# A change to a kernel

A Trainium2 kernel in raw Bass. Each change is traced through the code before it is run; then its result is given, and at the end why.

## The inputs

From the reference program:

~~~python
kernel_name = 'mk_seq_preln_d1_jaxref_r8_d4a0fb'
~~~

The reference program's inputs, by name, type and shape:

~~~text
L0_attn_x: float32 [2, 1024, 128]
L0_attn_Wq: float32 [512, 128]
L0_attn_Wk: float32 [512, 128]
L0_attn_Wv: float32 [1024, 128]
L0_attn_Wg: float32 [1024, 128]
L0_attn_Wo: float32 [128, 1024]
L0_attn_gn_weight: float32 [1024]
L0_attn_gn_bias: float32 [1024]
L0_ffn_centroids: float32 [8, 128]
L0_ffn_ln_g: float32 [8, 128]
L0_ffn_ln_b: float32 [8, 128]
L0_ffn_W1: float32 [8, 128, 512]
L0_ffn_b1: float32 [8, 512]
L0_ffn_W2: float32 [8, 512, 128]
L0_ffn_b2: float32 [8, 128]
~~~

## The kernel

This version passes the check below. Parts that the changes do not touch are left out, as marked.

~~~python
from contextlib import ExitStack
import numpy as np
import concourse.bass as bass
from concourse import mybir
F32 = mybir.dt.float32
F32R = mybir.dt.float32r
I32 = mybir.dt.int32
U32 = mybir.dt.uint32
ALU = mybir.AluOpType
ACT = mybir.ActivationFunctionType
AX = mybir.AxisListType
ds = bass.ds
P = 128
B, T, HID = 2, 1024, 128
H, D, V = 8, 64, 128
NC = T // P
HP = H // 2
E, F = 8, 512
FC = F // P
EPS = 1e-5
NTOK = B * T
NT = NTOK // P
SLOTS = NT + E - 1
SLOTW = SLOTS + 1
QT = NT
RING = 4
LEAD = RING + 1
LAG = LEAD + 1
_at = 0
def _col(n):
    global _at
    _at += n
    return slice(_at - n, _at)
C_ID = _col(P)
C_COS = _col(NC * D)
C_SIN = _col(NC * D)
C_GV = _col(H)
C_EPS = _col(H)
C_GCV = _col(HP * V)
C_MASK = _col(H * P)
C_PART = _col(1)
C_PAD = _col(1)
C_TRI = _col(P)
C_IOTA = _col(P)
C_SLOT = _col(SLOTW)
C_FIRST = _col(E)
C_STEP = _col(NT)
C_TOK = _col(NT)
C_ONES = _col(P)
C_ALL = _at
def constants():
# ... lines 52 to 56 left out
    cos = np.concatenate([np.cos(ang), np.cos(ang)], 1)
    sin = np.concatenate([-np.sin(ang), np.sin(ang)], 1)
    c[:, C_COS] = cos.reshape(NC, P, D).transpose(1, 0, 2).reshape(P, -1)
    c[:, C_SIN] = sin.reshape(NC, P, D).transpose(1, 0, 2).reshape(P, -1)
    gamma = 1.0 - 2.0 ** (-5.0 - np.arange(H, dtype=np.float64))
    c[:, C_GV] = gamma[None, :] ** (P - i)[:, None]
    c[:, C_EPS] = D * EPS * gamma[None, :] ** (-2.0 * i)[:, None]
    for half in range(2):
        c[half * D:(half + 1) * D, C_GCV] = np.repeat(gamma[half::2] ** P, V)
    causal = (i[None, :] >= i[:, None]).astype(np.float64)
    order = [2 * p + half for half in range(2) for p in range(HP)]
    c[:, C_MASK] = (causal[:, None, :] * gamma[order][None, :, None] ** -i[:, None, None].astype(np.float64)).reshape(P, -1)
    c[:, C_TRI] = i[:, None] < i[None, :]
    c[:, C_IOTA] = i
    c[:, C_PART] = i[:, None]
# ... lines 72 to 79 left out
def preln_retention_moe_kernel(nc, x_in, wqkvg_in, wo_in, gn_in, cen_in, lng_in, lnb_in,
                               w1_in, b1_in, w2_in, b2_in, const_in, out):
    ctx = ExitStack()
    with ctx:
        def sb(name, shape, dt=F32):
            return ctx.enter_context(nc.sbuf_tensor(name, shape, dt))
        def sem(name):
            return ctx.enter_context(nc.semaphore(name))
        payload = nc.dram_tensor("payload", (NTOK, 2 * HID), F32, kind="Internal").ap()
        cst = sb("cst", [P, C_ALL])
# ... lines 90 to 102 left out
        xn = sb("xn", [P, B, HID])
        xT_hi = sb("xT_hi", [P, B, P], F32R)
        xT_lo = sb("xT_lo", [P, B, P], F32R)
        rot = sb("rot", [P, 4, 512])
        rot_sin = sb("rot_sin", [P, 2, 512])
        kg = sb("kg", [P, B, 512])
        v_sb = sb("v_sb", [P, B, H * V])
        qkT = sb("qkT", [P, 4, 512])
        prob = sb("prob", [P, B, 2, 512])
        state = sb("state", [P, B, HP * V])
# ... lines 113 to 130 left out
        ve_u, rs_u, mean_u, nb_u = [small[:, 158 + 16 * k:174 + 16 * k].rearrange("p (b h) -> p b h", b=B) for k in range(4)]
        tmp_u = [small[:, 222 + 8 * k:230 + 8 * k] for k in range(3)]
        bankA, bankB, bankC, bankD = [ctx.enter_context(nc.psum_tensor(f"bank{c}", [P, 512], F32)) for c in "ABCD"]
        ring = [bankA, bankD, bankB, bankC]
        bankU = [[ctx.enter_context(nc.psum_tensor(f"bankU{b}{par}", [P, 512], F32)) for par in range(2)] for b in range(B)]
        route = sb("route", [P, 128])
        best, first, rank, tile_f, row_f = [route[:, 2 * k:2 * k + 2] for k in range(5)]
        eq, chosen, before, placed = [route[:, 16 + 16 * k:32 + 16 * k].rearrange("p (b e) -> p b e", b=B) for k in range(4)]
# ... lines 139 to 150 left out
        table = sb("table", [P, SLOTW + LAG, 2], U32)
# ... lines 152 to 157 left out
        resid = sgf[:, 1536:2048].rearrange("p (r n) -> p r n", r=RING)
        exT = sgf[:, 2048:2048 + 2 * P].rearrange("p (a t) -> p a t", a=2)
        hidT = sgf[:, 2560:3584].rearrange("p (a c t) -> p a c t", a=2, c=FC)
        w1_cur = sb("w1_cur", [P, 2, F])
        w2_cur = sb("w2_cur", [P, RING, F])
        b1_cur = sb("b1_cur", [P, RING, FC])
        ident = cst[:, C_ID]
        cos_t = cst[:, C_COS].rearrange("p (n d) -> p n d", d=D)
        sin_t = cst[:, C_SIN].rearrange("p (n d) -> p n d", d=D)
        mask_t = cst[:, C_MASK].rearrange("p (a n) -> p a n", a=2)
        x_in_sem = [sem(f"x_in_sem{i}") for i in range(2)]
        id_in = sem("id_in")
        c_in = [sem(f"c_in{i}") for i in range(2)]
        w_in = [sem(f"w_in{i}") for i in range(3)]
        small_in = sem("small_in")
        wo_in_sem = sem("wo_in_sem")
# ... lines 174 to 181 left out
        qk_mm, rot_mul, rot_add = sem("qk_mm"), sem("rot_mul"), sem("rot_add")
        v_mm, v_done = sem("v_mm"), sem("v_done")
        qkT_mm, qkT_done = sem("qkT_mm"), sem("qkT_done")
        sc_mm, sc_done = sem("sc_mm"), sem("sc_done")
        u_mm, u_var, u_rstd, z_done = sem("u_mm"), sem("u_var"), sem("u_rstd"), sem("z_done")
        kg_done, decayed, st_mm, st_done = sem("kg_done"), sem("decayed"), sem("st_mm"), sem("st_done")
        zT_mm, za_done, y_done, y_dve = sem("zT_mm"), sem("za_done"), sem("y_done"), sem("y_dve")
        wo_mm, x2_done = sem("wo_mm"), sem("x2_done")
        z_var, z_rstd, z_nb, z2_done, rn_done, rs_done = (sem(n) for n in ("z_var", "z_rstd", "z_nb", "z2_done", "rn_done", "rs_done"))
# ... lines 191 to 204 left out
        block = ctx.enter_context(nc.Block())
        @block.sync
        def _(sp):
            x_rows = x_in.rearrange("b (n p) d -> p b n d", p=P)
            for b in range(B):
                sp.dma_start(x_all[:, b, 0:2, :], x_rows[:, b, 0:2, :]).then_inc(x_in_sem[0], 16)
            sp.dma_start(cst[:, C_ID], const_in[:, C_ID]).then_inc(id_in, 16)
            for i in range(3):
                sp.dma_start(w_raw[:, 1024 * i:1024 * i + 1024], wqkvg_in[:, 1024 * i:1024 * i + 1024]).then_inc(w_in[i], 16)
            sp.dma_start(cst[:, P:C_GCV.start], const_in[:, P:C_GCV.start]).then_inc(c_in[0], 16)
            for b in range(B):
                sp.dma_start(x_all[:, b, 2:NC, :], x_rows[:, b, 2:NC, :]).then_inc(x_in_sem[1], 16)
            sp.dma_start(cst[:, C_GCV.start:C_ALL], const_in[:, C_GCV.start:C_ALL]).then_inc(c_in[1], 16)
            sp.dma_start(gn[:, :, :], gn_in).then_inc(small_in, 16)
            sp.dma_start(cen[:, :], cen_in).then_inc(small_in, 16)
            sp.dma_start(lng[:, :], lng_in).then_inc(small_in, 16)
            sp.dma_start(lnb[:, :], lnb_in).then_inc(small_in, 16)
            sp.dma_start(wo[:, :, :], wo_in).then_inc(wo_in_sem, 16)
            sp.dma_start(w1[:, :], w1_in).then_inc(w1_in_sem, 16)
            sp.dma_start(w2[:, :, :, :], w2_in).then_inc(w2_in_sem, 16)
            sp.dma_start(b1[:, :], b1_in).then_inc(b_in[0], 16)
            sp.dma_start(b2_rep[:, :], b2_in.partition_broadcast(P)).then_inc(b_in[1], 16)
            def store_rows(n):
                sp.wait_ge(rn_done, n)
                sp.wait_ge(rs_done, n)
                sp.dma_start(payload.rearrange("(b n p) c -> p b n c", b=B, p=P)[:, :, ds(n - 1, 1), :]
                             .rearrange("p b a c -> p b (a c)"), rows[:, :, :]).then_inc(pay_out, 16)
            with sp.Fori(1, NC + 1) as n:
                store_rows(n)
        @block.gpsimd
        def _(pool):
            chain = {"base": 0, "n": 0}
            def link(ins):
                chain["n"] += 1
                ins.then_inc(pool_chain, 1)
                pool.wait_ge(pool_chain, chain["base"] + chain["n"])
# ... lines 241 to 244 left out
            def rstd(out_ap, in_ap):
                return pool.tensor_tensor(out_ap, in_ap, half_row[:, 0:in_ap.shape[1]], ALU.pow)
            def rstd_heads(n, b):
                pool.wait_ge(u_var, 2 * n + b + 1)
                link(rstd(rs_u[:, b, :], ve_u[:, b, :]))
                pool.tensor_tensor(nb_u[:, b, :], mean_u[:, b, :], rs_u[:, b, :], ALU.mult).then_inc(u_rstd, 1)
            def decay_state(n, b):
                pool.wait_ge(u_mm, 2 * n + b + 1)
                pool.tensor_tensor(state[:, b, :], state[:, b, :], cst[:, C_GCV], ALU.mult).then_inc(decayed, 1)
            def rotate(n, i):
                pool.wait_ge(rot_mul, 4 * n + i + 1)
                pool.tensor_tensor(rot[:, i, :], rot[:, i, :], rot_sin[:, i % 2, :], ALU.add).then_inc(rot_add, 1)
            def gate(n, j):
                pool.wait_ge(za_done, 4 * n + j + 1)
                y = yT[:, 2 * j:2 * j + 2, :].rearrange("p h n -> p (h n)")
                pool.tensor_tensor(y, y, sg[:, ds(n % 2, 1), 2 * j:2 * j + 2, :].rearrange("p a h n -> p (a h n)"),
                                   ALU.mult).then_inc(y_done, 1)
            def weigh_keys(n, b):
                pool.wait_ge(rot_add, 4 * n + 2 * b + 2)
                pool.tensor_tensor(kg[:, b, :].rearrange("p (h d) -> p h d", h=H),
                                   rot[:, 2 * b + 1, :].rearrange("p (h d) -> p h d", h=H),
                                   cst[:, C_GV].unsqueeze(2).broadcast_to([P, H, D]), ALU.mult).then_inc(kg_done, 1)
            def step(n, prev2, prev, cur, next1, next2):
                if prev:
                    gate(n - 1, 0)
                if next1:
                    for i in range(4):
                        rotate(n + 1, i)
                if prev:
                    if cur:
                        gate(n - 1, 1)
                    gate(n - 1, 2)
                    if cur:
                        gate(n - 1, 3)
                if cur:
                    rstd_heads(n, 0)
                    if prev and next1:
                        decay_state(n, 0)
                        decay_state(n, 1)
                    rstd_heads(n, 1)
                if prev:
                    pool.wait_ge(z_var, n)
                    rstd(rs_z, tmp_z[2]).then_inc(z_rstd, 1)
                    pool.wait_ge(z_rstd, 2 * n - 1)
                    link(pool.tensor_tensor(pool_z, rs_z, rs_z, ALU.mult))
                    link(pool.tensor_tensor(pool_z, pool_z, var_z, ALU.mult))
                    link(pool.tensor_tensor(pool_z, pool_z, eps_x[:, 0:B], ALU.add))
                    rstd(rs2_z, pool_z).then_inc(z_rstd, 1)
                    if prev2:
                        pool.wait_ge(pay_out, 16 * n - 16)
                    pool.wait_ge(z2_done, n)
                    pool.tensor_tensor(rows[:, :, 0:HID], x2[:, :, :], z2[:, :, :], ALU.add).then_inc(rs_done, 1)
                if next2:
                    for b in range(B):
                        pool.wait_ge(st_mm, 2 * n + b + 1)
                        weigh_keys(n + 1, b)
            def rstd_x(i, c):
                pool.wait_ge(x_var, i + 1)
                link(rstd(rs_x[:, c], ve_x[:, c]))
                pool.tensor_tensor(nb_x[:, c], mean_x[:, c], rs_x[:, c], ALU.mult).then_inc(x_nb, 1)
            rstd_x(0, slice(0, 2 * B))
            for i in range(4):
                rotate(0, i)
            for b in range(B):
                weigh_keys(0, b)
            rstd_x(1, slice(2 * B, NT))
            step(0, False, False, True, True, True)
            step(1, False, True, True, True, True)
# ... lines 313 to 323 left out
            def place(t, slot):
                pool.tensor_tensor(at[:, slot, :], table[:, ds(t, 1), :].rearrange("p a w -> p (a w)"), zero_u[:, :],
                                   ALU.add).then_inc(row_placed, 1)
            def gather(j, slot):
                pool.indirect_dma_start(out=erow[:, j, :], out_offset=None, in_=payload,
                                        in_offset=bass.IndirectOffsetOnAxis(ap=at[:, slot, 1:2], axis=0),
                                        bounds_check=last_token, oob_is_err=False).then_inc(e_in[j], 16)
            def scatter(j):
                pool.indirect_dma_start(out=out.rearrange("b t d -> (b t) d"), in_=eout[:, j, :], in_offset=None,
                                        out_offset=bass.IndirectOffsetOnAxis(ap=at[:, (j + 1) % RING, 0:1], axis=0),
                                        bounds_check=last_token, oob_is_err=False).then_inc(e_out[j], 16)
# ... lines 335 to 388 left out
            def x_high(n):
                act.wait_ge(xT_mm, n + 1)
                act.activation(xT_hi[:, :, :].rearrange("p b t -> p (b t)"), bankU[0][1][:, 0:B * P], ACT.Copy).then_inc(xT_hi_done, 1)
# ... lines 392 to 410 left out
            def copy_z2(n, bank):
                act.wait_ge(z2T_mm, n + 1)
                act.activation(z2T[:, :, :].rearrange("p b t -> p (b t)"), bank[:, 0:B * P], ACT.Copy).then_inc(z2T_done, 1)
            def copy_logits(n, bank):
                act.wait_ge(lg_mm, n + 1)
                act.activation(logit[:, :, :].rearrange("p b e -> p (b e)"), bank[:, 256:256 + B * E], ACT.Copy).then_inc(lg_done, 1)
            def copy_v(n):
                for i in range(4):
                    act.wait_ge(v_mm, 4 * n + i + 1)
                    act.activation(v_sb[:, i // 2, 512 * (i % 2):512 * (i % 2) + 512], ring[i][:, :], ACT.Copy).then_inc(v_done, 1)
            def copy_qk(n):
                for i in range(4):
                    act.wait_ge(qkT_mm, 4 * n + i + 1)
                    act.activation(qkT[:, i, :], ring[i][:, :], ACT.Copy).then_inc(qkT_done, 1)
            def step(n, prev2, prev, cur, next1, next2):
                if prev:
                    for j in range(4):
                        weigh_heads(n - 1, j)
                        if j == 1 and not cur:
                            copy_logits(n - 2, bankB)
                if next1:
                    open_gate(n + 1, prev)
                if next2:
                    normalise_x(n + 2)
                if cur:
                    normalise_heads(n, 0)
                if next1:
                    copy_v(n + 1)
                if prev and next1:
                    copy_z2(n - 1, bankU[0][0])
                if next2:
                    x_high(n + 2)
                if next1:
                    copy_qk(n + 1)
                if prev and next1:
                    copy_logits(n - 1, bankU[0][0])
                if cur:
                    normalise_heads(n, 1)
                if not next1:
                    copy_z2(n - 1, bankB)
                if not cur:
                    copy_logits(n - 1, bankB)
# ... lines 453 to 496 left out
        def _(pe):
# ... lines 498 to 501 left out
            def x_turn(n):
                pe.wait_ge(xn_done, n + 1)
                for b in range(B):
                    mm = pe.transpose(bankU[0][1][:, b * P:(b + 1) * P], xn[:, b, :], ident)
                mm.then_inc(xT_mm, 1)
            def project_qk(n, free, values):
                pe.wait_ge(xT_lo_done, n + 1)
                for i in range(4):
                    pe.wait_ge(free, values[i])
                    s = slice(1024 + 512 * (i % 2), 1536 + 512 * (i % 2))
                    split3(ring[i][:, :], xT_hi[:, i // 2, :], xT_lo[:, i // 2, :], w_hi[:, s], w_lo[:, s]).then_inc(qk_mm, 1)
# ... lines 513 to 524 left out
            def project_v(n, prev3, prev2, prev):
                for i in range(4):
                    if not prev:
                        pe.wait_ge(rot_mul, 4 * n + i + 1)
                    elif i == 0:
                        if prev2:
                            pe.wait_ge(x2_done, n - 1)
                        else:
                            pe.wait_ge(sg_done, 4 * n + 1)
                    elif i >= 2:
                        pe.wait_ge(st_done, 2 * n - 3 + i)
                    elif prev3:
                        pe.wait_ge(ids_add, n - 2)
                    else:
                        pe.wait_ge(sg_done, 4 * n + 2)
                    s = slice(2048 + 512 * (i % 2), 2560 + 512 * (i % 2))
                    split3(ring[i][:, :], xT_hi[:, i // 2, :], xT_lo[:, i // 2, :], w_hi[:, s], w_lo[:, s]).then_inc(v_mm, 1)
            def turn_z(n, logits_read, has_x):
                pe.wait_ge(z_done, 2 * n + 2)
                for j in range(4):
                    if j == 0 and logits_read is not None:
                        pe.wait_ge(lg_done, logits_read)
                    if j == 1 and has_x:
                        pe.wait_ge(xT_lo_done, n + 3)
                    for h in (2 * j, 2 * j + 1):
                        for b in range(B):
                            c = (h % 2) * 256 + b * P
                            mm = pe.transpose(bankU[j // 2][j % 2][:, c:c + P], z[:, b, h * V:(h + 1) * V], ident)
                    mm.then_inc(zT_mm, 1)
            def turn_qk(n):
                for i in range(4):
                    pe.wait_ge(rot_add, 4 * n + i + 1)
                    pe.wait_ge(v_done, 4 * n + i + 1)
                    for p in range(HP):
                        mm = pe.transpose(ring[i][:, p * P:(p + 1) * P], rot[:, i, p * P:(p + 1) * P], ident)
                    mm.then_inc(qkT_mm, 1)
            def rank_tokens(n, bank):
                pe.wait_ge(chosen_done, n + 1)
                o = bank[:, 0:B * E]
                pe.matmul(o, cst[:, C_TRI], chosen.rearrange("p b e -> p (b e)"), start=True, stop=False)
                pe.matmul(o, cst[:, C_ONES], before.rearrange("p b e -> p (b e)"), start=False, stop=True).then_inc(rank_mm, 1)
            def spread_tokens(n):
                pe.wait_ge(one_done, n + 1)
# ... lines 568 to 571 left out
            def scores(n, b):
                pe.wait_ge(qkT_done, 4 * n + 2 * b + 2)
                for h in range(H):
                    par, p = h % 2, h // 2
                    q = qkT[par * D:(par + 1) * D, 2 * b, p * P:(p + 1) * P]
                    k = qkT[par * D:(par + 1) * D, 2 * b + 1, p * P:(p + 1) * P]
                    mm = pe.matmul(ring[2 * b + par][:, p * P:(p + 1) * P], k, q, start=True, stop=True)
                    if h >= H - 2:
                        mm.then_inc(sc_mm, 1)
            def project_out_pair(n, j):
                if j % 2 == 0:
                    pe.wait_ge(y_done, 4 * n + j // 2 + 1)
                else:
                    pe.wait_ge(y_dve, j // 2 + 1)
                for h in (2 * j, 2 * j + 1):
                    for b in range(B):
                        mm = pe.matmul([bankC, bankU[0][0]][b][:, 0:HID], yT[:, h, b * P:(b + 1) * P], wo[:, h, :],
                                       start=(h == 0), stop=(h == H - 1))
                return mm
# ... lines 591 to 597 left out
            def retain(n, b, prev):
# ... lines 599 to 608 left out
                for p in range(HP):
                    for par in range(2):
                        h = 2 * p + par
                        mm = pe.matmul(bankU[b][par][:, p * V:(p + 1) * V], prob[:, b, par, p * P:(p + 1) * P],
                                       v_sb[:, b, h * V:(h + 1) * V], start=not prev, stop=True, skip_group_check=True)
                mm.then_inc(u_mm, 1)
            def update_state(n, b):
                pe.wait_ge(kg_done, 2 * n + b + 1)
                pe.wait_ge(sg_done, 4 * n + 7 + b)
                for h in range(H):
                    par, p = h % 2, h // 2
                    mm = pe.matmul([bankB, bankC][b][par * D:(par + 1) * D, p * V:(p + 1) * V],
                                   kg[:, b, h * D:(h + 1) * D], v_sb[:, b, h * V:(h + 1) * V], start=True, stop=True)
                mm.then_inc(st_mm, 1)
            def turn_z2(n, bank):
                pe.wait_ge(z2_done, n + 1)
                for b in range(B):
                    mm = pe.transpose(bank[:, b * P:(b + 1) * P], z2[:, b, :], ident)
                mm.then_inc(z2T_mm, 1)
            def logits(n, bank):
                pe.wait_ge(z2T_done, n + 1)
                for b in range(B):
                    mm = pe.matmul(bank[:, 256 + b * E:256 + (b + 1) * E], z2T[:, b, :], cen[:, :], start=True, stop=True)
                mm.then_inc(lg_mm, 1)
            def step(n, prev2, prev, cur, next1, next2):
                if cur:
                    scores(n, 0)
                    scores(n, 1)
                if next1:
                    project_qk(n + 1, sc_done, [4 * n + i + 1 for i in range(4)])
                if prev:
                    turn_z(n - 1, (n - 1 if cur else n - 2) if prev2 else None, next1)
                if not cur:
                    logits(n - 2, bankB)
                    pe.wait_ge(rank_read, n - 2)
# ... lines 644 to 676 left out
                    project_out_pair(n - 1, 2)
                    project_out_pair(n - 1, 3).then_inc(wo_mm, 1)
                if next1:
                    update_state(n, 0)
                    update_state(n, 1)
                    project_v(n + 1, prev2, prev, True)
                    if prev:
                        pe.wait_ge(z_done, 2 * n + 1)
# ... lines 685 to 695 left out
                    pe.wait_ge(z_done, 2 * n + 1)
                    x_turn(n + 2)
                if next1:
                    turn_qk(n + 1)
                if next1 and prev:
                    logits(n - 1, bankU[0][0])
            pe.wait_ge(id_in, 16)
            x_turn(0)
            pe.wait_ge(w_lo_done, 1)
# ... lines 705 to 707 left out
            pe.wait_ge(w_lo_done, 3)
            project_v(0, False, False, False)
            x_turn(1)
            turn_qk(0)
            step(0, False, False, True, True, True)
            pe.wait_ge(c_in[1], 16)
            pe.wait_ge(small_in, 64)
            pe.wait_ge(wo_in_sem, 16)
            step(1, False, True, True, True, True)
            with pe.Fori(2, NC - 2) as n:
                step(n, True, True, True, True, True)
            step(NC - 2, True, True, True, True, False)
            step(NC - 1, True, True, True, False, False)
            step(NC, True, True, False, False, False)
            pe.wait_ge(chosen_done, NC)
            for i, a in enumerate((before, chosen)):
                mm = pe.matmul(bankC[:, 0:E], cst[:, C_ONES], a[:, B - 1, :], start=(i == 0), stop=(i == 1))
            mm.then_inc(totals_mm, 1)
            pe.wait_ge(x2_done, NC)
            rank_tokens(NC - 1, bankA)
# ... lines 728 to 776 left out
        def _(eng):
            chain = {"base": 0, "n": 0}
            def link(ins):
                chain["n"] += 1
                ins.then_inc(dve, 1)
                eng.wait_ge(dve, chain["base"] + chain["n"])
            def merge_stats(st, mean, tmp):
                eng.tensor_tensor(tmp[0], st[:, :, 1], st[:, :, 4], ALU.subtract)
                eng.tensor_tensor(tmp[1], st[:, :, 2], st[:, :, 5], ALU.add)
                link(eng.tensor_tensor(tmp[2], st[:, :, 1], st[:, :, 4], ALU.add))
                eng.tensor_scalar(mean, tmp[2], -0.5, None, ALU.mult)
                link(eng.tensor_tensor(tmp[0], tmp[0], tmp[0], ALU.mult))
                link(eng.scalar_tensor_tensor(out=tmp[1], in0=tmp[0], scalar=P / 4.0, in1=tmp[1], op0=ALU.mult, op1=ALU.add))
            def x_low(n):
                eng.wait_ge(xT_hi_done, n + 1)
                eng.tensor_tensor(xT_lo[:, :, :].rearrange("p b t -> p (b t)"), bankU[0][1][:, 0:B * P],
                                  xT_hi[:, :, :].rearrange("p b t -> p (b t)").bitcast(F32), ALU.subtract).then_inc(xT_lo_done, 1)
            def rotate(n, i, prev):
                eng.wait_ge(qk_mm, 4 * n + i + 1)
                src = ring[i][:, :].rearrange("p (h d) -> p h d", h=H)
                cos = cos_t[:, ds(n, 1), :].broadcast_to([P, H, D])
                if i % 2 and prev:
                    eng.wait_ge(kg_done, 2 * n - 1 + i // 2)
                eng.tensor_tensor(rot[:, i, :].rearrange("p (h d) -> p h d", h=H), src, cos, ALU.mult)
                if i >= 2:
                    eng.wait_ge(rot_add, 4 * n + i - 1)
                swapped = ring[i][:, :].rearrange("p (h s d) -> p h s d", h=H, s=2)[:, :, ::-1, :]
                sin = sin_t[:, ds(n, 1), :].rearrange("p a (s d) -> p a s d", s=2).broadcast_to([P, H, 2, D // 2])
                eng.tensor_tensor(rot_sin[:, i % 2, :].rearrange("p (h s d) -> p h s d", h=H, s=2), swapped, sin,
                                  ALU.mult).then_inc(rot_mul, 1)
            def head_stats(n, b):
                eng.wait_ge(u_mm, 2 * n + b + 1)
                for h in range(H):
                    ins = eng.bn_stats(st_u[:, b, h, :], bankU[b][h % 2][:, (h // 2) * V:(h // 2 + 1) * V])
                link(ins)
                merge_stats(st_u[:, b, :, :], mean_u[:, b, :], tmp_u)
                eng.scalar_tensor_tensor(out=ve_u[:, b, :], in0=tmp_u[1], scalar=1.0 / V, in1=cst[:, C_EPS],
                                         op0=ALU.mult, op1=ALU.add).then_inc(u_var, 1)
            def gate(n, j):
                eng.wait_ge(za_done, 4 * n + j + 1)
                y = yT[:, 2 * j:2 * j + 2, :].rearrange("p h n -> p (h n)")
                eng.tensor_tensor(y, y, sg[:, n % 2, 2 * j:2 * j + 2, :].rearrange("p h n -> p (h n)"), ALU.mult).then_inc(y_dve, 1)
            def state_add(n, b, has_prev):
                eng.wait_ge(st_mm, 2 * n + b + 1)
                bank = [bankB, bankC][b]
                if has_prev:
                    eng.wait_ge(decayed, 2 * n - 2 + b + 1)
                    ins = eng.tensor_tensor(state[:, b, :], bank[:, :], state[:, b, :], ALU.add)
                else:
                    ins = eng.tensor_copy(state[:, b, :], bank[:, :])
                ins.then_inc(st_done, 1)
            def per_token(ap, n):
                return ap.unsqueeze(2).broadcast_to([P, B, n])
            def place_tokens(n, bank):
                eng.wait_ge(rank_mm, n + 1)
                eng.tensor_tensor(placed, bank[:, 0:B * E].rearrange("p (b e) -> p b e", b=B), chosen,
                                  ALU.mult).then_inc(rank_read, 1)
                eng.wait_ge(rank_read, n + 1)
                link(eng.tensor_reduce(rank, placed, AX.X, ALU.add))
                link(eng.tensor_copy(rank_i[:, 0:2], rank))
                eng.tensor_scalar(rank_i[:, 2:4], rank_i[:, 0:2], 7, None, ALU.logical_shift_right)
                link(eng.tensor_scalar(rank_i[:, 4:6], rank_i[:, 0:2], P - 1, None, ALU.bitwise_and))
                eng.tensor_tensor(placed, chosen, per_token(cst[:, C_TOK][:, ds(n * B, B)], E), ALU.mult)
                link(eng.tensor_copy(route[:, 6:10], rank_i[:, 2:6]))
                link(eng.tensor_tensor(same_tile, cst[:, C_IOTA][:, 0:QT].unsqueeze(1).broadcast_to([P, B, QT]),
                                       per_token(tile_f, QT), ALU.is_equal))
                eng.tensor_tensor(one_row[:, :, :], cst[:, C_IOTA].unsqueeze(1).broadcast_to([P, B, P]), per_token(row_f, P), ALU.is_equal)
                eng.tensor_tensor(one_tile[:, :, :, :], placed.unsqueeze(3).broadcast_to([P, B, E, QT]),
                                  same_tile.unsqueeze(2).broadcast_to([P, B, E, QT]), ALU.mult).then_inc(one_done, 1)
            def add_tokens(n):
                eng.wait_ge(ids_mm, n + 1)
                eng.tensor_tensor(ids[:, :], ids[:, :], bankD[:, 0:P], ALU.add).then_inc(ids_add, 1)
# ... lines 849 to 858 left out
            def step(n, prev2, prev, cur, next1, next2):
                if cur:
                    for i in range(4):
                        eng.wait_ge(sc_mm, 4 * n + i + 1)
                        eng.tensor_tensor(prob[:, i // 2, i % 2, :], ring[i][:, :], mask_t[:, i % 2, :], ALU.mult).then_inc(sc_done, 1)
                if not cur:
                    gate(n - 1, 1)
                if prev2:
                    choose(n - 2)
                if not cur:
                    gate(n - 1, 3)
                if next1:
                    for i in range(4):
                        rotate(n + 1, i, True)
                if prev2 and (next1 or not cur):
                    place_tokens(n - 2, bankA)
                if cur:
                    head_stats(n, 0)
                    head_stats(n, 1)
                if prev2 and next1:
                    add_tokens(n - 2)
                if cur and not next1:
                    place_tokens(n - 2, bankC)
                if prev:
                    eng.wait_ge(wo_mm, n)
                    if cur:
                        eng.tensor_tensor(x2[:, :, :], x_all[:, :, ds(n - 1, 1), :].rearrange("p b a d -> p b (a d)"),
                                          bankA[:, 0:B * HID].rearrange("p (b d) -> p b d", b=B), ALU.add).then_inc(x2_done, 1)
                    else:
                        for b in range(B):
                            ins = eng.tensor_tensor(x2[:, b, :], x_all[:, b, n - 1, :], [bankC, bankU[0][0]][b][:, 0:HID], ALU.add)
                        ins.then_inc(x2_done, 1)
                    eng.wait_ge(x2_done, n)
                    for b in range(B):
                        ins = eng.bn_stats(st_z[:, b, :], x2[:, b, :])
                    link(ins)
                    merge_stats(st_z, mean_z, tmp_z)
                    eng.tensor_scalar(var_z, tmp_z[1], 1.0 / P, None, ALU.mult)
                    eng.tensor_scalar(tmp_z[2], tmp_z[1], 1.0 / P, EPS, ALU.mult, ALU.add).then_inc(z_var, 1)
                if next1:
                    state_add(n, 0, prev)
                    state_add(n, 1, prev)
                if prev:
                    eng.wait_ge(z_rstd, 2 * n - 1)
                    for b in range(B):
                        ins = eng.tensor_scalar(z2[:, b, :], x2[:, b, :], mean_z[:, b:b + 1], rs_z[:, b:b + 1], ALU.add, ALU.mult)
                    ins.then_inc(z2_done, 1)
                    eng.wait_ge(z2_done, n)
                    if prev2:
                        eng.wait_ge(pay_out, 16 * n - 16)
                    eng.wait_ge(z_rstd, 2 * n)
                    for b in range(B):
                        ins = eng.tensor_scalar(rows[:, b, HID:2 * HID], z2[:, b, :], rs2_z[:, b:b + 1], None, ALU.mult)
                    ins.then_inc(rn_done, 1)
                if cur and not next1:
                    add_tokens(n - 2)
                if next2:
                    x_low(n + 2)
            def x_stats(i, n0, n1):
                eng.wait_ge(x_in_sem[i], 16 * B)
                for n in range(n0, n1):
                    for b in range(B):
                        ins = eng.bn_stats(st_x[:, n * B + b, :], x_all[:, b, n, :])
                link(ins)
                c = slice(n0 * B, n1 * B)
                merge_stats(st_x[:, c, :], mean_x[:, c], [t[:, c] for t in tmp_x])
                eng.tensor_scalar(ve_x[:, c], tmp_x[1][:, c], 1.0 / P, EPS, ALU.mult, ALU.add).then_inc(x_var, 1)
# ... lines 926 to 932 left out
                eng.tensor_tensor(w_lo[:, s], w_raw[:, s], w_hi[:, s].bitcast(F32), ALU.subtract).then_inc(w_lo_done, 1)
                if i == 0:
                    x_low(0)
            eng.wait_ge(c_in[0], 16)
            eng.wait_ge(c_in[1], 16)
            for i in range(4):
                rotate(0, i, False)
            x_stats(1, 2, NC)
            x_low(1)
            step(0, False, False, True, True, True)
            step(1, False, True, True, True, True)
            links = 5 + 4 + 2 * 4 + 6
            base = chain["n"]
            with eng.Fori(2, NC - 2) as n:
                chain.update(base=(n - 2) * links + base, n=0)
                step(n, True, True, True, True, True)
                assert chain["n"] == links, chain["n"]
# ... lines 950 to 1001 left out
            def expert(k):
                return eng.value_load(expert_i[0:1, ds(k, 1)], min_val=0, max_val=E - 1)
# ... lines 1004 to 1026 left out
def kernel(L0_attn_x, L0_attn_Wq, L0_attn_Wk, L0_attn_Wv, L0_attn_Wg, L0_attn_Wo, L0_attn_gn_weight, L0_attn_gn_bias,
# ... lines 1028 to 1030 left out
    def a(v):
        return np.asarray(v)
# ... lines 1033 to 1048 left out
    args = [nc.dram_tensor(f"in_{n}", v.shape, mybir.dt.from_np(v.dtype), kind="ExternalInput").ap() for n, v in ins.items()]
    out = nc.dram_tensor("out", (B, T, HID), F32, kind="ExternalOutput").ap()
# ... lines 1051 to 1054 left out
~~~

## The check

Each version is built for the chip and then run in the instruction-level simulator with its race detector on. The run must end, and the outputs must be finite and agree with the reference within bounds. A version can fail by a data race, a semaphore race, a deadlock, NaN or inf, wrong values, a read of memory that it has not written, or a refusal by the build. The simulator fills memory that was never written with NaN and refuses most reads of bytes that still belong to an earlier tile. The race detector takes semaphore waits and drains, with what follows from them, as order. Queue order serves between TensorE's matmuls and transposes, except in the row-tile case below; on another engine it does not order a compute instruction's write after an earlier compute instruction's read, whatever the distance. It also counts as data races, when nothing orders them, two engines on one PSUM bank and 32-partition quadrant, reads included; two matmuls from different row tiles of one tiling mode into one bank and quadrant; and two Pool instructions in which different Q7 cores both read or both write the same 16 partitions, the cores being counted from each operand's start partition. A wait on an engine's compute instruction covers its earlier compute instructions. Most reads of SBUF or PSUM bytes last written under another tensor's name are refused, padding included.

## Change 1, to the kernel above

~~~diff
--- before.py
+++ after.py
@@ -34,10 +34,10 @@
 C_ID = _col(P)
 C_COS = _col(NC * D)
 C_SIN = _col(NC * D)
-C_GV = _col(H)
-C_EPS = _col(H)
-C_GCV = _col(HP * V)
-C_MASK = _col(H * P)
+C_EPS = _col(NC * H)
+C_KCOS = _col(NC * H * D // 2)
+C_KSIN = _col(NC * H * D)
+C_MASK = _col(P)
 C_PART = _col(1)
 C_PAD = _col(1)
 C_TRI = _col(P)
@@ -59,13 +59,13 @@
     c[:, C_COS] = cos.reshape(NC, P, D).transpose(1, 0, 2).reshape(P, -1)
     c[:, C_SIN] = sin.reshape(NC, P, D).transpose(1, 0, 2).reshape(P, -1)
     gamma = 1.0 - 2.0 ** (-5.0 - np.arange(H, dtype=np.float64))
-    c[:, C_GV] = gamma[None, :] ** (P - i)[:, None]
-    c[:, C_EPS] = D * EPS * gamma[None, :] ** (-2.0 * i)[:, None]
-    for half in range(2):
-        c[half * D:(half + 1) * D, C_GCV] = np.repeat(gamma[half::2] ** P, V)
-    causal = (i[None, :] >= i[:, None]).astype(np.float64)
-    order = [2 * p + half for half in range(2) for p in range(HP)]
-    c[:, C_MASK] = (causal[:, None, :] * gamma[order][None, :, None] ** -i[:, None, None].astype(np.float64)).reshape(P, -1)
+    t = np.arange(T, dtype=np.float64) - T // 2
+    rise = (gamma[None, :] ** -t[:, None]).reshape(NC, P, H).transpose(1, 0, 2)
+    c[:, C_EPS] = (D * EPS * rise * rise).reshape(P, -1)
+    for cols, table in ((C_KCOS, cos[:, 0:D // 2]), (C_KSIN, sin)):
+        table = table.astype(np.float64).reshape(NC, P, 1, -1).transpose(1, 0, 2, 3)
+        c[:, cols] = (rise[:, :, :, None] * table).reshape(P, -1)
+    c[:, C_MASK] = i[None, :] >= i[:, None]
     c[:, C_TRI] = i[:, None] < i[None, :]
     c[:, C_IOTA] = i
     c[:, C_PART] = i[:, None]
@@ -103,9 +103,9 @@
         xn = sb("xn", [P, B, HID])
         xT_hi = sb("xT_hi", [P, B, P], F32R)
         xT_lo = sb("xT_lo", [P, B, P], F32R)
-        rot = sb("rot", [P, 4, 512])
+        rot_q = sb("rot_q", [P, B, 512])
+        rot_k = sb("rot_k", [P, 2, B, 512])
         rot_sin = sb("rot_sin", [P, 2, 512])
-        kg = sb("kg", [P, B, 512])
         v_sb = sb("v_sb", [P, B, H * V])
         qkT = sb("qkT", [P, 4, 512])
         prob = sb("prob", [P, B, 2, 512])
@@ -158,15 +158,24 @@
         resid = sgf[:, 1536:2048].rearrange("p (r n) -> p r n", r=RING)
         exT = sgf[:, 2048:2048 + 2 * P].rearrange("p (a t) -> p a t", a=2)
         hidT = sgf[:, 2560:3584].rearrange("p (a c t) -> p a c t", a=2, c=FC)
-        w1_cur = sb("w1_cur", [P, 2, F])
-        w2_cur = sb("w2_cur", [P, RING, F])
+        w1_cur = qkT[:, 0:2, :]
+        w2_cur = v_sb[:, :, :].rearrange("p b (r n) -> p (b r) n", n=F)
         b1_cur = sb("b1_cur", [P, RING, FC])
         ident = cst[:, C_ID]
         cos_t = cst[:, C_COS].rearrange("p (n d) -> p n d", d=D)
         sin_t = cst[:, C_SIN].rearrange("p (n d) -> p n d", d=D)
-        mask_t = cst[:, C_MASK].rearrange("p (a n) -> p a n", a=2)
+        kcos_t = cst[:, C_KCOS].rearrange("p (n h d) -> p n h d", n=NC, h=H)
+        ksin_t = cst[:, C_KSIN].rearrange("p (n m) -> p n m", n=NC)
+        eps_t = cst[:, C_EPS].rearrange("p (n h) -> p n h", n=NC)
+        mask_t = cst[:, C_MASK].unsqueeze(1).broadcast_to([P, HP, P])
+        def rotated(n, i):
+            if i % 2 == 0:
+                return rot_q[:, i // 2, :]
+            return rot_k[:, ds(n % 2, 1), i // 2, :].rearrange("p a m -> p (a m)")
+        def rotated_at(odd, i):
+            return rot_k[:, odd, i // 2, :] if i % 2 else rot_q[:, i // 2, :]
         x_in_sem = [sem(f"x_in_sem{i}") for i in range(2)]
-        id_in = sem("id_in")
+        id_in, k_in = sem("id_in"), sem("k_in")
         c_in = [sem(f"c_in{i}") for i in range(2)]
         w_in = [sem(f"w_in{i}") for i in range(3)]
         small_in = sem("small_in")
@@ -184,7 +193,7 @@
         qkT_mm, qkT_done = sem("qkT_mm"), sem("qkT_done")
         sc_mm, sc_done = sem("sc_mm"), sem("sc_done")
         u_mm, u_var, u_rstd, z_done = sem("u_mm"), sem("u_var"), sem("u_rstd"), sem("z_done")
-        kg_done, decayed, st_mm, st_done = sem("kg_done"), sem("decayed"), sem("st_mm"), sem("st_done")
+        st_mm, st_done = sem("st_mm"), sem("st_done")
         zT_mm, za_done, y_done, y_dve = sem("zT_mm"), sem("za_done"), sem("y_done"), sem("y_dve")
         wo_mm, x2_done = sem("wo_mm"), sem("x2_done")
         z_var, z_rstd, z_nb, z2_done, rn_done, rs_done = (sem(n) for n in ("z_var", "z_rstd", "z_nb", "z2_done", "rn_done", "rs_done"))
@@ -211,15 +220,21 @@
             sp.dma_start(cst[:, C_ID], const_in[:, C_ID]).then_inc(id_in, 16)
             for i in range(3):
                 sp.dma_start(w_raw[:, 1024 * i:1024 * i + 1024], wqkvg_in[:, 1024 * i:1024 * i + 1024]).then_inc(w_in[i], 16)
-            sp.dma_start(cst[:, P:C_GCV.start], const_in[:, P:C_GCV.start]).then_inc(c_in[0], 16)
+            sp.dma_start(cst[:, P:C_KCOS.start], const_in[:, P:C_KCOS.start]).then_inc(c_in[0], 16)
+            for cols in (C_KCOS, C_KSIN):
+                s = slice(cols.start, cols.start + (cols.stop - cols.start) // 4)
+                sp.dma_start(cst[:, s], const_in[:, s]).then_inc(c_in[0], 16)
             for b in range(B):
                 sp.dma_start(x_all[:, b, 2:NC, :], x_rows[:, b, 2:NC, :]).then_inc(x_in_sem[1], 16)
-            sp.dma_start(cst[:, C_GCV.start:C_ALL], const_in[:, C_GCV.start:C_ALL]).then_inc(c_in[1], 16)
+            sp.dma_start(cst[:, C_MASK.start:C_ALL], const_in[:, C_MASK.start:C_ALL]).then_inc(c_in[1], 16)
             sp.dma_start(gn[:, :, :], gn_in).then_inc(small_in, 16)
             sp.dma_start(cen[:, :], cen_in).then_inc(small_in, 16)
             sp.dma_start(lng[:, :], lng_in).then_inc(small_in, 16)
             sp.dma_start(lnb[:, :], lnb_in).then_inc(small_in, 16)
             sp.dma_start(wo[:, :, :], wo_in).then_inc(wo_in_sem, 16)
+            for cols in (C_KCOS, C_KSIN):
+                s = slice(cols.start + (cols.stop - cols.start) // 4, cols.stop)
+                sp.dma_start(cst[:, s], const_in[:, s]).then_inc(k_in, 16)
             sp.dma_start(w1[:, :], w1_in).then_inc(w1_in_sem, 16)
             sp.dma_start(w2[:, :, :, :], w2_in).then_inc(w2_in_sem, 16)
             sp.dma_start(b1[:, :], b1_in).then_inc(b_in[0], 16)
@@ -248,39 +263,28 @@
                 pool.wait_ge(u_var, 2 * n + b + 1)
                 link(rstd(rs_u[:, b, :], ve_u[:, b, :]))
                 pool.tensor_tensor(nb_u[:, b, :], mean_u[:, b, :], rs_u[:, b, :], ALU.mult).then_inc(u_rstd, 1)
-            def decay_state(n, b):
-                pool.wait_ge(u_mm, 2 * n + b + 1)
-                pool.tensor_tensor(state[:, b, :], state[:, b, :], cst[:, C_GCV], ALU.mult).then_inc(decayed, 1)
             def rotate(n, i):
                 pool.wait_ge(rot_mul, 4 * n + i + 1)
-                pool.tensor_tensor(rot[:, i, :], rot[:, i, :], rot_sin[:, i % 2, :], ALU.add).then_inc(rot_add, 1)
+                pool.tensor_tensor(rotated(n, i), rotated(n, i), rot_sin[:, i % 2, :], ALU.add).then_inc(rot_add, 1)
             def gate(n, j):
                 pool.wait_ge(za_done, 4 * n + j + 1)
                 y = yT[:, 2 * j:2 * j + 2, :].rearrange("p h n -> p (h n)")
                 pool.tensor_tensor(y, y, sg[:, ds(n % 2, 1), 2 * j:2 * j + 2, :].rearrange("p a h n -> p (a h n)"),
                                    ALU.mult).then_inc(y_done, 1)
-            def weigh_keys(n, b):
-                pool.wait_ge(rot_add, 4 * n + 2 * b + 2)
-                pool.tensor_tensor(kg[:, b, :].rearrange("p (h d) -> p h d", h=H),
-                                   rot[:, 2 * b + 1, :].rearrange("p (h d) -> p h d", h=H),
-                                   cst[:, C_GV].unsqueeze(2).broadcast_to([P, H, D]), ALU.mult).then_inc(kg_done, 1)
             def step(n, prev2, prev, cur, next1, next2):
                 if prev:
                     gate(n - 1, 0)
+                    if cur:
+                        gate(n - 1, 1)
                 if next1:
                     for i in range(4):
                         rotate(n + 1, i)
                 if prev:
-                    if cur:
-                        gate(n - 1, 1)
                     gate(n - 1, 2)
                     if cur:
                         gate(n - 1, 3)
                 if cur:
                     rstd_heads(n, 0)
-                    if prev and next1:
-                        decay_state(n, 0)
-                        decay_state(n, 1)
                     rstd_heads(n, 1)
                 if prev:
                     pool.wait_ge(z_var, n)
@@ -294,10 +298,6 @@
                         pool.wait_ge(pay_out, 16 * n - 16)
                     pool.wait_ge(z2_done, n)
                     pool.tensor_tensor(rows[:, :, 0:HID], x2[:, :, :], z2[:, :, :], ALU.add).then_inc(rs_done, 1)
-                if next2:
-                    for b in range(B):
-                        pool.wait_ge(st_mm, 2 * n + b + 1)
-                        weigh_keys(n + 1, b)
             def rstd_x(i, c):
                 pool.wait_ge(x_var, i + 1)
                 link(rstd(rs_x[:, c], ve_x[:, c]))
@@ -305,8 +305,6 @@
             rstd_x(0, slice(0, 2 * B))
             for i in range(4):
                 rotate(0, i)
-            for b in range(B):
-                weigh_keys(0, b)
             rstd_x(1, slice(2 * B, NT))
             step(0, False, False, True, True, True)
             step(1, False, True, True, True, True)
@@ -551,12 +549,12 @@
                             c = (h % 2) * 256 + b * P
                             mm = pe.transpose(bankU[j // 2][j % 2][:, c:c + P], z[:, b, h * V:(h + 1) * V], ident)
                     mm.then_inc(zT_mm, 1)
-            def turn_qk(n):
+            def turn_qk(n, odd):
                 for i in range(4):
                     pe.wait_ge(rot_add, 4 * n + i + 1)
                     pe.wait_ge(v_done, 4 * n + i + 1)
                     for p in range(HP):
-                        mm = pe.transpose(ring[i][:, p * P:(p + 1) * P], rot[:, i, p * P:(p + 1) * P], ident)
+                        mm = pe.transpose(ring[i][:, p * P:(p + 1) * P], rotated_at(odd, i)[:, p * P:(p + 1) * P], ident)
                     mm.then_inc(qkT_mm, 1)
             def rank_tokens(n, bank):
                 pe.wait_ge(chosen_done, n + 1)
@@ -612,13 +610,12 @@
                         mm = pe.matmul(bankU[b][par][:, p * V:(p + 1) * V], prob[:, b, par, p * P:(p + 1) * P],
                                        v_sb[:, b, h * V:(h + 1) * V], start=not prev, stop=True, skip_group_check=True)
                 mm.then_inc(u_mm, 1)
-            def update_state(n, b):
-                pe.wait_ge(kg_done, 2 * n + b + 1)
+            def update_state(n, b, odd):
                 pe.wait_ge(sg_done, 4 * n + 7 + b)
                 for h in range(H):
                     par, p = h % 2, h // 2
                     mm = pe.matmul([bankB, bankC][b][par * D:(par + 1) * D, p * V:(p + 1) * V],
-                                   kg[:, b, h * D:(h + 1) * D], v_sb[:, b, h * V:(h + 1) * V], start=True, stop=True)
+                                   rotated_at(odd, 2 * b + 1)[:, h * D:(h + 1) * D], v_sb[:, b, h * V:(h + 1) * V], start=True, stop=True)
                 mm.then_inc(st_mm, 1)
             def turn_z2(n, bank):
                 pe.wait_ge(z2_done, n + 1)
@@ -630,14 +627,14 @@
                 for b in range(B):
                     mm = pe.matmul(bank[:, 256 + b * E:256 + (b + 1) * E], z2T[:, b, :], cen[:, :], start=True, stop=True)
                 mm.then_inc(lg_mm, 1)
-            def step(n, prev2, prev, cur, next1, next2):
+            def step(n, odd, prev2, prev, cur, next1, next2):
                 if cur:
                     scores(n, 0)
                     scores(n, 1)
+                if prev:
+                    turn_z(n - 1, (n - 1 if cur else n - 2) if prev2 else None, next1)
                 if next1:
                     project_qk(n + 1, sc_done, [4 * n + i + 1 for i in range(4)])
-                if prev:
-                    turn_z(n - 1, (n - 1 if cur else n - 2) if prev2 else None, next1)
                 if not cur:
                     logits(n - 2, bankB)
                     pe.wait_ge(rank_read, n - 2)
@@ -677,8 +674,8 @@
                     project_out_pair(n - 1, 2)
                     project_out_pair(n - 1, 3).then_inc(wo_mm, 1)
                 if next1:
-                    update_state(n, 0)
-                    update_state(n, 1)
+                    update_state(n, 0, odd)
+                    update_state(n, 1, odd)
                     project_v(n + 1, prev2, prev, True)
                     if prev:
                         pe.wait_ge(z_done, 2 * n + 1)
@@ -696,7 +693,7 @@
                     pe.wait_ge(z_done, 2 * n + 1)
                     x_turn(n + 2)
                 if next1:
-                    turn_qk(n + 1)
+                    turn_qk(n + 1, 1 - odd)
                 if next1 and prev:
                     logits(n - 1, bankU[0][0])
             pe.wait_ge(id_in, 16)
@@ -708,17 +705,18 @@
             pe.wait_ge(w_lo_done, 3)
             project_v(0, False, False, False)
             x_turn(1)
-            turn_qk(0)
-            step(0, False, False, True, True, True)
+            turn_qk(0, 0)
+            step(0, 0, False, False, True, True, True)
             pe.wait_ge(c_in[1], 16)
             pe.wait_ge(small_in, 64)
             pe.wait_ge(wo_in_sem, 16)
-            step(1, False, True, True, True, True)
-            with pe.Fori(2, NC - 2) as n:
-                step(n, True, True, True, True, True)
-            step(NC - 2, True, True, True, True, False)
-            step(NC - 1, True, True, True, False, False)
-            step(NC, True, True, False, False, False)
+            step(1, 1, False, True, True, True, True)
+            with pe.Fori(1, NC // 2 - 1) as m:
+                for odd in range(2):
+                    step(2 * m + odd, odd, True, True, True, True, True)
+            step(NC - 2, 0, True, True, True, True, False)
+            step(NC - 1, 1, True, True, True, False, False)
+            step(NC, 0, True, True, False, False, False)
             pe.wait_ge(chosen_done, NC)
             for i, a in enumerate((before, chosen)):
                 mm = pe.matmul(bankC[:, 0:E], cst[:, C_ONES], a[:, B - 1, :], start=(i == 0), stop=(i == 1))
@@ -791,18 +789,20 @@
                 eng.wait_ge(xT_hi_done, n + 1)
                 eng.tensor_tensor(xT_lo[:, :, :].rearrange("p b t -> p (b t)"), bankU[0][1][:, 0:B * P],
                                   xT_hi[:, :, :].rearrange("p b t -> p (b t)").bitcast(F32), ALU.subtract).then_inc(xT_lo_done, 1)
-            def rotate(n, i, prev):
+            def rotate(n, i):
                 eng.wait_ge(qk_mm, 4 * n + i + 1)
-                src = ring[i][:, :].rearrange("p (h d) -> p h d", h=H)
-                cos = cos_t[:, ds(n, 1), :].broadcast_to([P, H, D])
-                if i % 2 and prev:
-                    eng.wait_ge(kg_done, 2 * n - 1 + i // 2)
-                eng.tensor_tensor(rot[:, i, :].rearrange("p (h d) -> p h d", h=H), src, cos, ALU.mult)
+                src = ring[i][:, :].rearrange("p (h s d) -> p h s d", h=H, s=2)
+                dst = rotated(n, i).rearrange("p (h s d) -> p h s d", h=H, s=2)
+                if i % 2:
+                    cos = kcos_t[:, ds(n, 1), :, :].rearrange("p a h d -> p (a h) d").unsqueeze(2).broadcast_to([P, H, 2, D // 2])
+                    sin = ksin_t[:, ds(n, 1), :].rearrange("p a (h s d) -> p (a h) s d", h=H, s=2)
+                else:
+                    cos = cos_t[:, ds(n, 1), :].rearrange("p a (s d) -> p a s d", s=2).broadcast_to([P, H, 2, D // 2])
+                    sin = sin_t[:, ds(n, 1), :].rearrange("p a (s d) -> p a s d", s=2).broadcast_to([P, H, 2, D // 2])
+                eng.tensor_tensor(dst, src, cos, ALU.mult)
                 if i >= 2:
                     eng.wait_ge(rot_add, 4 * n + i - 1)
-                swapped = ring[i][:, :].rearrange("p (h s d) -> p h s d", h=H, s=2)[:, :, ::-1, :]
-                sin = sin_t[:, ds(n, 1), :].rearrange("p a (s d) -> p a s d", s=2).broadcast_to([P, H, 2, D // 2])
-                eng.tensor_tensor(rot_sin[:, i % 2, :].rearrange("p (h s d) -> p h s d", h=H, s=2), swapped, sin,
+                eng.tensor_tensor(rot_sin[:, i % 2, :].rearrange("p (h s d) -> p h s d", h=H, s=2), src[:, :, ::-1, :], sin,
                                   ALU.mult).then_inc(rot_mul, 1)
             def head_stats(n, b):
                 eng.wait_ge(u_mm, 2 * n + b + 1)
@@ -810,7 +810,8 @@
                     ins = eng.bn_stats(st_u[:, b, h, :], bankU[b][h % 2][:, (h // 2) * V:(h // 2 + 1) * V])
                 link(ins)
                 merge_stats(st_u[:, b, :, :], mean_u[:, b, :], tmp_u)
-                eng.scalar_tensor_tensor(out=ve_u[:, b, :], in0=tmp_u[1], scalar=1.0 / V, in1=cst[:, C_EPS],
+                eng.scalar_tensor_tensor(out=ve_u[:, b, :], in0=tmp_u[1], scalar=1.0 / V,
+                                         in1=eps_t[:, ds(n, 1), :].rearrange("p a h -> p (a h)"),
                                          op0=ALU.mult, op1=ALU.add).then_inc(u_var, 1)
             def gate(n, j):
                 eng.wait_ge(za_done, 4 * n + j + 1)
@@ -820,7 +821,6 @@
                 eng.wait_ge(st_mm, 2 * n + b + 1)
                 bank = [bankB, bankC][b]
                 if has_prev:
-                    eng.wait_ge(decayed, 2 * n - 2 + b + 1)
                     ins = eng.tensor_tensor(state[:, b, :], bank[:, :], state[:, b, :], ALU.add)
                 else:
                     ins = eng.tensor_copy(state[:, b, :], bank[:, :])
@@ -860,7 +860,8 @@
                 if cur:
                     for i in range(4):
                         eng.wait_ge(sc_mm, 4 * n + i + 1)
-                        eng.tensor_tensor(prob[:, i // 2, i % 2, :], ring[i][:, :], mask_t[:, i % 2, :], ALU.mult).then_inc(sc_done, 1)
+                        eng.tensor_tensor(prob[:, i // 2, i % 2, :].rearrange("p (h n) -> p h n", h=HP),
+                                          ring[i][:, :].rearrange("p (h n) -> p h n", h=HP), mask_t, ALU.mult).then_inc(sc_done, 1)
                 if not cur:
                     gate(n - 1, 1)
                 if prev2:
@@ -869,7 +870,7 @@
                     gate(n - 1, 3)
                 if next1:
                     for i in range(4):
-                        rotate(n + 1, i, True)
+                        rotate(n + 1, i)
                 if prev2 and (next1 or not cur):
                     place_tokens(n - 2, bankA)
                 if cur:
@@ -933,16 +934,17 @@
                 eng.tensor_tensor(w_lo[:, s], w_raw[:, s], w_hi[:, s].bitcast(F32), ALU.subtract).then_inc(w_lo_done, 1)
                 if i == 0:
                     x_low(0)
-            eng.wait_ge(c_in[0], 16)
+            eng.wait_ge(c_in[0], 48)
             eng.wait_ge(c_in[1], 16)
             for i in range(4):
-                rotate(0, i, False)
+                rotate(0, i)
             x_stats(1, 2, NC)
             x_low(1)
             step(0, False, False, True, True, True)
             step(1, False, True, True, True, True)
             links = 5 + 4 + 2 * 4 + 6
             base = chain["n"]
+            eng.wait_ge(k_in, 32)
             with eng.Fori(2, NC - 2) as n:
                 chain.update(base=(n - 2) * links + base, n=0)
                 step(n, True, True, True, True, True)
~~~

### Trace

1. The hunks, in order.
 - Columns: C_GV and C_GCV go; C_EPS becomes NC*H wide, C_KCOS and C_KSIN are new, C_MASK shrinks to P.
 - `constants`: fills `rise`, the scaled cos/sin tables and a plain causal mask.
 - Buffers: `rot` and `kg` become `rot_q` and a two-slot `rot_k`.
 - `w1_cur` and `w2_cur` become views of `qkT` and `v_sb`. New views and `rotated`, `rotated_at` appear.
 - Semaphores: `k_in` is new; `kg_done` and `decayed` go.
 - Sync queue: the constants are loaded in more pieces.
 - Pool: `decay_state` and `weigh_keys` go, and gate(n-1, 1) moves before the rotates.
 - PE: `odd` parameters, `turn_z` before `project_qk`, loop unrolled by two.
 - Vector: `rotate`, `head_stats`, `state_add` and the mask multiply change; the waits on `c_in[0]` and `k_in` change.

2. Widths. C_KCOS has 8*8*32 = 2048 columns and C_KSIN 8*8*64 = 4096. `rise` is (P, NC, H) after the transpose. `cos[:, 0:32]` becomes (P, NC, 1, 32), so the product flattens to 2048; the sin table gives 4096. `eps_t` is 64 columns and `mask_t` 128. All shapes agree with their slices.

3. Does the algebra still hold? Keys are now scaled by gamma^-t with t = -512..511, so scores and state both carry gamma^-s and no decay of the state is due. The common factor gamma^t on a query row is removed by the head normalisation, provided epsilon is scaled by gamma^-2t, and `D * EPS * rise * rise` does that. For the smallest gamma, 0.96875, `rise` runs from about e^-16 to e^16. Its square times 64e-5 stays between about 1e-17 and 1e11, within fp32. The mask needs only the causal part. The algebra is consistent.

4. Operands of `rotate`. `src` is [P, 8, 2, 32]. For odd i, `cos` is [P, 8, 1, 32] broadcast to [P, 8, 2, 32], and `sin` is [P, 8, 2, 32]. For even i, `cos_t[:, ds(n,1), :]` rearranges to [P, 1, 2, 32] and broadcasts to [P, 8, 2, 32]. One input is in PSUM and one in SBUF, within the Trainium skill's PSUM page limit of one tensor input from PSUM for VectorE. Nothing is illegal here.

5. Slot reuse in `rot_k`. At step n Vector writes slot (n+1)%2, last used by keys n-1. Their last reader is `update_state(n - 1, b, odd)`, which raises `st_mm`. Vector's `state_add(n - 1, b, ...)` waits `eng.wait_ge(st_mm, 2 * (n-1) + b + 1)` inside step n-1, before the rotates of step n. `turn_qk(n - 1)` is earlier on PE than that update. For n = 2: slot 1 held keys 1, and state_add(1, 1) waits st_mm 4. The slot reuse is ordered by `state_add`.

6. Reuse of `rot_q`. Vector writes queries n+1 after `eng.wait_ge(qk_mm, 4 * (n+1) + i + 1)`. That matmul follows `turn_qk(n)` on PE, and MATMULs complete in program order, so the transposes have read `rot_q`. Pool's in-place add finishes before `turn_qk` through `rot_add`. This closes too. `rot_sin` keeps its `rot_add` wait for i >= 2. For i = 0, 1 of the next step, `qk_mm` was reached only after `turn_qk` had waited all the `rot_add` of the previous chunk.

7. PE parity. `pe.Fori(1, NC // 2 - 1)` gives m = 1, 2 and n = 2, 3, 4, 5, the same range as `Fori(2, NC - 2)`. Steps 6, 7, 8 then take odd = 0, 1, 0. `turn_qk(n + 1, 1 - odd)` reads the slot (n+1)%2 that Vector and Pool address with `ds(n % 2, 1)`. The parities agree.

8. PE order. `turn_z(n - 1)` now precedes `project_qk(n + 1)`. It waits z_done 2n, lg_done n-1 and xT_lo_done n+2. These come from ScalarE and Vector work of the previous step: `x_low(n + 1)` ends Vector's step n-1, and the logits of chunk n-2 are issued at the end of PE's step n-1. None of them needs `project_qk(n + 1)`. Part of normalise_heads is left out, but it serves chunk n-1 at the earlier step. No printed cycle appears. Pool's gate(n-1, 1) before the rotates needs za_done from `weigh_heads(n-1, 1)`, which follows turn_z; that also comes earlier now.

9. First constant loads. `c_in[0]` receives three DMAs: columns P to C_KCOS.start, and the first quarter of each of the two key tables. Vector waits `eng.wait_ge(c_in[0], 48)`, the full count of all three. C_MASK to the end arrives under `c_in[1]`, waited at 16. The quarter of C_KCOS is 2048/4 = 512 columns; each chunk takes 8*32 = 256, so chunks 0 and 1 are covered. The quarter of C_KSIN is 1024 columns at 512 per chunk, again chunks 0 and 1.

10. Remaining constant loads. Chunks 2 to 7 arrive through
 `sp.dma_start(cst[:, s], const_in[:, s]).then_inc(k_in, 16)`,
 twice, total 32. The only printed wait is Vector's `eng.wait_ge(k_in, 32)`, placed after `step(1, False, True, True, True, True)` and before the Fori at n = 2. Which chunk does each step rotate? `rotate(0, i)` before the steps takes chunk 0. step(0) has next1 True and runs `rotate(n + 1, i)` with n = 1. step(1) also has next1 True and runs `rotate(2, i)`.

11. Trip n = 1, i = 1, by hand. `rotate(2, 1)` forms `kcos_t[:, ds(2, 1), :, :]`, columns 512 to 767 of C_KCOS, and `ksin_t[:, ds(2, 1), :]`, columns 1024 to 1535 of C_KSIN. Both lie just past the quarter boundary and are written only by the `k_in` DMAs. Is there an earlier wait that implies their landing? Up to there Vector waits `c_in[0]`, `c_in[1]`, the x and weight loads, and compute semaphores such as `qk_mm` 10. Behind those, PE waits `id_in`, `c_in[1]`, `small_in` and `wo_in_sem`. None is incremented by the two `k_in` DMAs, which are issued after `wo`. `k_in` is new, so the unchanged left-out lines cannot wait on it. The Trainium skill's DMA page says that only the full completion count shows that data has landed, and that issue order on one queue does not order completion. The read is unordered with the DMA write.

12. How does it show? In simulated time the `k_in` loads are issued early on the sync queue, and Vector reaches step(1) after all the start-up work and a whole chunk, so the bytes may well have landed and the values may be right. The detector needs only the missing order between DMA write and Vector read. Were the DMA late, the same read would meet unwritten NaN.

13. Remaining places. `w1_cur` as `qkT[:, 0:2, :]` is [P, 2, 512], and `w2_cur` as "p (b r) n" of `v_sb` is [P, 4, 512]; sizes match. Their writers are in left-out lines, so their order after the last `scores` and `retain` reads cannot be settled. `head_stats` reads `eps_t`, covered by `c_in[0]` at 48.

14. Weighing. The algebra, slots and parities close. The one defect found on printed lines is the `k_in` wait placed one step too late: step(1) already rotates chunk 2, whose key tables nothing orders before the read. It exists on every schedule. The forecast is a data race on `cst` between the sync-queue DMA and Vector's `rotate(2, 1)`; NaN from unwritten bytes is the less likely form.

Verdict before the run: it fails with a data race (chance of passing: 4 in 100).

### Result

The version failed with a data race.

~~~text
RaceCondition: Single-core race (core 0)
READ(cst) without proper synchronization with prior op WRITE(cst) that updates k_in to 16, but this READ only waited on k_in >= 0. The prior op is SDMA packets on HWDGE queue of SP (qSPDynamicHW) engines 0,1,2,3,4,5,6,7,8,9,10,11,12,13,14,15 (#17 on engine 0).
Prior Instruction I-69 :  SP DMACopy out=[dt.float32@cst_set+1728:[[7938, 128], [1, 1536]]] in=[dt.float32@in_constants_set+1728:[[7938, 128], [1, 1536]]] queue=qSPDynamicHW mode=Copy oob_is_err=True cce_op=AluOpType.bypass single_packet=False ant_dge_precooked=True  update:S[k_in]+=16
Current Instruction I-3086 : DVE TensorTensor wait:S[qk_mm]>=10 out=[dt.float32@rot_k_set:[[2048, 128], [1, 512]]] in=[dt.float32@bankD_set:[[512, 128], [1, 512]], dt.float32@cst_set+1728:[[7938, 128], [32, 8], [0, 2], [1, 32]]] op=AluOpType.mult 
~~~

## Trying a fix

Steps 10 and 11 hold. I-69 fills columns 1728 onward of `cst`, C_KCOS past its first quarter, under `k_in`; I-3086 is `rotate(2, 1)`, `qk_mm` 10, reading them in `step(1)` with `k_in` 0. The wait for 32 must precede that step and cover both tables.

~~~diff
--- before.py
+++ after.py
@@ -942,8 +942,8 @@
             x_low(1)
             step(0, False, False, True, True, True)
+            eng.wait_ge(k_in, 32)
             step(1, False, True, True, True, True)
             links = 5 + 4 + 2 * 4 + 6
             base = chain["n"]
-            eng.wait_ge(k_in, 32)
             with eng.Fori(2, NC - 2) as n:
                 chain.update(base=(n - 2) * links + base, n=0)
~~~

Vector now has both late table loads before `rotate(2, i)`, and only Vector is seen to read them. Chunks 0 and 1 stay covered by `c_in[0]` at 48. The two DMAs wait on no compute, so the earlier wait closes no cycle, and it leaves `links` and `base` alone. What remains is a hidden second fault, above all in the reuse of `qkT` and `v_sb` by the expert weights, whose writers are left out. A pass is likely. Chance of passing: 83 in 100.

The patched version passed the check.

The run confirms that the wait for both loads, placed before `step(1, ...)`, cures the reported race, and no second fault showed; the patched version was not run on a chip. The whole change is kept. What the patch gives up is the chance for the score and mask work at the head of Vector's `step(1, ...)` to overlap a late load. The printed code shows no other place to mend.

## Why change 1 failed

The deciding rule, from the Trainium skill's DMA page, is that a DMA's data has landed once its full increment has arrived; here nothing ordered the read after a wait for it. The message names the missing order: the read had waited on `k_in` only for 0. Before the change one DMA brought both rotation tables whole, under `c_in[0]`, and Vector waited for its full 16 before `rotate(0, i, False)`. A chip has no order here either, so a late load would feed it stale bytes; whether one would be late is not run.

The trace in hindsight. The forecast was right, and steps 10 and 11 decided it. Step 10 mislabels one index: in `step(0, ...)` n is 0, not 1, so its `rotate(n + 1, i)` takes chunk 1; what it says of `step(1, ...)` stands. Step 3 is loose in one number: "between about 1e-17" should be about 5e-18, since 0.96875^1024 is near 7.6e-15 and is multiplied by 64e-5; it stays within fp32, so the conclusion holds. Step 8 leaned partly on the left-out normalise_heads, and step 13 left open the order of the `qkT` and `v_sb` views; the patched version keeps both and passes, which settles those doubts for the simulator.

To carry over. When a constant load is split by chunk under a new semaphore, compare each wait with the first step that reads that chunk, counting steps that work one chunk ahead, such as `rotate(n + 1, i)`.
